# A change to a kernel

A Trainium2 kernel in Tile for eight cores. Each change is traced through the code before it is run; then its result is given, and at the end why.

## The inputs

From the reference program:

~~~python
kernel_name = 'mk_macaron_d1_jaxref_r4_16e6c2'
_drawn_inputs = setup_float32
def setup_float32(seed: int=0):
    np.random.seed(seed)
    _w = jnp.asarray
    def _L0_attn_setup():
        import jax, jax.numpy as jnp
        import numpy as np
        B, T, C = (4, 1024, 256)
        H = 16
        LS = 64
        EPS = 1e-06
        def rmsnorm(x, w):
            xf = x.astype(jnp.float32)
            y = xf * jax.lax.rsqrt(jnp.mean(xf * xf, axis=-1, keepdims=True) + EPS)
            return y.astype(x.dtype) * w
        key = jax.random.key(0)
        k1, k2, k3 = jax.random.split(key, 3)
        x = jax.random.normal(k1, (B, T, C), dtype=jnp.float32)
        w_qkv = jax.random.normal(k2, (C, 3 * C), dtype=jnp.float32) * (1.0 / np.sqrt(C))
        ln_w = jnp.ones((C,), dtype=jnp.float32)
        w_proj = jax.random.normal(k3, (C, C), dtype=jnp.float32) * (1.0 / np.sqrt(C))
        return {'x': x, 'w_qkv': w_qkv, 'ln_w': ln_w, 'w_proj': w_proj}
    _L0_attn_in = _L0_attn_setup()
    def _L0_ffn_setup():
        import jax, jax.numpy as jnp
        import numpy as np
        B, S, H = (4, 512, 256)
        E, K = (8, 2)
        I_R, I_S = (4 * H, 8 * H)
        CAP_FACTOR = 1.25
        SCALE = 1.0
        key = jax.random.key(0)
        ks = jax.random.split(key, 9)
        std = 0.02
        return {'x': jax.random.normal(ks[0], (B, S, H), jnp.float32), 'router_w': std * jax.random.normal(ks[1], (E, H), jnp.float32), 'rg': std * jax.random.normal(ks[2], (E, H, I_R), jnp.float32), 'ru': std * jax.random.normal(ks[3], (E, H, I_R), jnp.float32), 'rd': std * jax.random.normal(ks[4], (E, I_R, H), jnp.float32), 'sg': std * jax.random.normal(ks[5], (H, I_S), jnp.float32), 'su': std * jax.random.normal(ks[6], (H, I_S), jnp.float32), 'sd': std * jax.random.normal(ks[7], (I_S, H), jnp.float32)}
    _L0_ffn_in = _L0_ffn_setup()
    _d = {'L0_attn_x': _L0_attn_in['x'], 'L0_attn_w_qkv': _L0_attn_in['w_qkv'], 'L0_attn_ln_w': _L0_attn_in['ln_w'], 'L0_attn_w_proj': _L0_attn_in['w_proj'], 'L0_ffn_router_w': _L0_ffn_in['router_w'], 'L0_ffn_rg': _L0_ffn_in['rg'], 'L0_ffn_ru': _L0_ffn_in['ru'], 'L0_ffn_rd': _L0_ffn_in['rd'], 'L0_ffn_sg': _L0_ffn_in['sg'], 'L0_ffn_su': _L0_ffn_in['su'], 'L0_ffn_sd': _L0_ffn_in['sd']}
    _x0 = _d['L0_attn_x']
    _d['L0_attn_x'] = jax.random.normal(jax.random.fold_in(jax.random.key(0), 1), (2, 2048, 256), dtype=_x0.dtype)
    del _x0
    return _d
def setup_float32(seed=0):
    import zlib
    import numpy as np
    out = dict(_drawn_inputs(seed))
    spreads = {'L0_attn_ln_w': (1.0, 0.2)}
    factors = {'L0_ffn_router_w': 3.758, 'L0_ffn_rg': 3.293, 'L0_ffn_ru': 3.254, 'L0_ffn_rd': 3.248}
    for name, (base, spread) in spreads.items():
        noise = np.random.default_rng([zlib.crc32(name.encode()), seed]).standard_normal(out[name].shape)
        drawn = base * np.exp(spread * noise) if base else spread * noise
        out[name] = jnp.asarray(drawn.astype(out[name].dtype))
    for name, factor in factors.items():
        out[name] = (out[name] * factor).astype(out[name].dtype)
    return out
def setup_inputs():
    return {k: jnp.asarray(v).astype(jnp.bfloat16) for k, v in setup_float32(0).items()}
~~~

## The kernel

This version passes the check below.

~~~python
from contextlib import nullcontext
import numpy as np
import ml_dtypes
import concourse.bass as bass
from concourse import mybir
from concourse.replica_groups import get_cc_xor_peer_info
F32 = mybir.dt.float32
BF = mybir.dt.bfloat16
FH = mybir.dt.float16
I32 = mybir.dt.int32
U32 = mybir.dt.uint32
ALU = mybir.AluOpType
ACTF = mybir.ActivationFunctionType
AX = mybir.AxisListType.X
GROUPS = [list(range(8))]
CORE = ("core_a", "core_b", "hbm")
EPS_LN = 1e-5
EPS_ATT = 1e-6
EPS_MOE = float(np.finfo(np.float32).eps)
NEG = -1e30
def input_shard_spec():
    return {
        "L0_attn_x": ("core_a", ("core_b", "hbm"), None),
        "L0_ffn_rg": (CORE, None, None),
        "L0_ffn_ru": (CORE, None, None),
        "L0_ffn_rd": (CORE, None, None),
    }
def _constants():
    p = np.arange(128)
    e8 = np.arange(8)
    ident = np.eye(128, dtype=np.float32)
    tri2 = (p[:, None] <= p[None, :]).astype(np.float32) - 1.0 - 4096.0 * ident
    ones = np.ones((128, 128), np.float32)
    osel = np.zeros((128, 32), np.float32)
    for t in range(4):
        for e in range(8):
            osel[t * 8 + e, e * 4 + t] = 1.0
    before = np.zeros((128, 15, 4, 8), np.float32)
    for t1 in range(4):
        for e in range(8):
            for r in range(15):
                for t in range(4):
                    if 4 * (r - 7) + t1 < t:
                        before[t1 * 8 + e, r, t, e] = 1.0
    cb = np.concatenate([ident, tri2, ones, osel, before.reshape(128, 480)], axis=1).astype(ml_dtypes.bfloat16)
    q = p % 64
    causal1 = np.where(np.arange(64)[None, :] <= q[:, None], 0.0, NEG)
    causal = np.tile(causal1, (1, 8))
    basel = np.zeros((128, 8, 2, 64), np.float32)
    for k in range(64):
        basel[k, :, :, k] = 1.0
    for a in range(8):
        for h2 in range(2):
            basel[64 + 2 * a + h2, a, h2, :] = 1.0
            basel[80 + 2 * a + h2, a, h2, :] = 1.0
    caust = np.zeros((128, 128), np.float32)
    caust[0:64, :] = np.where(np.arange(64)[:, None] <= (np.arange(128) % 64)[None, :], 0.0, NEG)
    ca = np.concatenate([causal, basel.reshape(128, 1024), np.tile(caust, (1, 4))], axis=1).astype(
        ml_dtypes.bfloat16
    )
    hm = (p[:, None] // 16 == np.arange(8)[None, :]).astype(np.float32)
    hmask = np.repeat(hm, 64, axis=1)
    iota0 = np.broadcast_to(p[None, :].astype(np.float32), (128, 128))
    rowid = 32.0 * p[:, None] + np.arange(32)[None, :] - 2048.0
    ch = np.concatenate([ident, iota0, rowid, hmask], axis=1).astype(np.float16)
    scan = np.ones((32,), np.float32)
    scan[0] = 0.0
    ebase = np.tile(640.0 * e8, 4)
    cf = np.concatenate(
        [
            np.broadcast_to(scan[None, :], (128, 32)),
            np.broadcast_to(np.arange(5.0)[None, :], (128, 5)),
            np.broadcast_to(ebase[None, :], (128, 32)),
            np.broadcast_to(e8[None, :].astype(np.float32), (128, 8)),
            np.full((128, 8), -0.5),
            np.ones((128, 128)),
        ],
        axis=1,
    ).astype(np.float32)
    return [np.ascontiguousarray(a) for a in (cb, ca, ch, cf)]
def kernel(tc, ins, outs):
    nc = tc.nc
    x_in = ins["L0_attn_x"]
    out = outs[0]
    cb_np, ca_np, ch_np, cf_np = _constants()
    cb_d = nc.inline_tensor(cb_np, name="const_bf")
    ca_d = nc.inline_tensor(ca_np, name="const_at")
    ch_d = nc.inline_tensor(ch_np, name="const_h")
    cf_d = nc.inline_tensor(cf_np, name="const_f")
    with (
        tc.sbuf_pool(name="const", bufs=1) as cp,
        tc.sbuf_pool(name="wts", bufs=1) as wp,
        tc.sbuf_pool(name="per", bufs=1) as pp,
        tc.sbuf_pool(name="work", bufs=2) as wk,
        tc.psum_pool(name="ps", bufs=2) as ps,
    ):
        pid = nc.vector.partition_id()
        xb = pp.tile([128, 4, 256], BF, name="xb")
        xv = x_in[0].rearrange("(t p) c -> p t c", p=128)
        nc.sync.dma_start(out=xb[:, 0:2], in_=xv[:, 0:2])
        nc.sync.dma_start(out=xb[:, 2:4], in_=xv[:, 2:4])
        cb = cp.tile([128, cb_np.shape[1]], BF, name="cb")
        nc.scalar.dma_start(out=cb[:], in_=cb_d[:, :])
        cf = cp.tile([128, cf_np.shape[1]], F32, name="cf")
        nc.scalar.dma_start(out=cf[:], in_=cf_d[:, :])
        ch = cp.tile([128, ch_np.shape[1]], FH, name="ch")
        nc.scalar.dma_start(out=ch[:], in_=ch_d[:, :])
        ident = cb[:, 0:128]
        tri2 = cb[:, 128:256]
        ones = cb[:, 256:384]
        oselc = cb[0:32, 384:416]
        beforec = cb[0:32, 416:896]
        identh = ch[:, 0:128]
        iota0 = ch[:, 128:256]
        rowid = ch[:, 256:288]
        hmaskc = ch[:, 288:800]
        scanm = cf[:, 0:32]
        iota5 = cf[:, 32:37]
        ebase = cf[:, 37:69]
        iota8 = cf[:, 69:77]
        mhalf = cf[:, 77:85]
        onesf = cf[:, 85:213]
        rw = cp.tile([8, 256], BF, name="rw")
        nc.sync.dma_start(out=rw[:], in_=ins["L0_ffn_router_w"][:, :])
        lnw = cp.tile([128, 2], BF, name="lnw")
        nc.scalar.dma_start(out=lnw[:], in_=ins["L0_attn_ln_w"].rearrange("(k p) -> p k", p=128))
        w_sg = wp.tile([128, 2, 2048], BF, name="w_sg")
        w_su = wp.tile([128, 2, 2048], BF, name="w_su")
        w_sd = wp.tile([128, 16, 256], BF, name="w_sd")
        w_rg = wp.tile([128, 2, 1024], BF, name="w_rg")
        w_ru = wp.tile([128, 2, 1024], BF, name="w_ru")
        w_rd = wp.tile([128, 8, 256], BF, name="w_rd")
        w_qkv = wp.tile([128, 2, 768], BF, name="w_qkv")
        w_pr = wp.tile([128, 2, 256], BF, name="w_pr")
        ca = cp.tile([128, ca_np.shape[1]], BF, name="ca")
        causal = ca[:, 0:512]
        basel = ca[0:96, 512:1536].rearrange("p (a c) -> p a c", a=8)
        baser = ca[:, 1536:2048].rearrange("p (t c) -> p t c", t=4)
        sg_v = ins["L0_ffn_sg"].rearrange("(k p) i -> p k i", p=128)
        su_v = ins["L0_ffn_su"].rearrange("(k p) i -> p k i", p=128)
        for c in range(4):
            s = slice(c * 512, (c + 1) * 512)
            nc.sync.dma_start(out=w_sg[:, :, s], in_=sg_v[:, :, s])
            nc.sync.dma_start(out=w_su[:, :, s], in_=su_v[:, :, s])
        def hold(w, src):
            nc.gpsimd.tensor_copy(w[(slice(0, 1), 0, slice(0, 1))], src)
        def load_routed(src):
            for w, n in ((w_rg, "rg"), (w_ru, "ru"), (w_rd, "rd")):
                hold(w, src)
                nc.sync.dma_start(out=w[:], in_=ins["L0_ffn_" + n][0].rearrange("(k p) i -> p k i", p=128))
        def load_rest(src):
            hold(w_sd, src)
            nc.sync.dma_start(out=w_sd[:], in_=ins["L0_ffn_sd"].rearrange("(k p) i -> p k i", p=128))
            hold(w_qkv, src)
            nc.sync.dma_start(out=w_qkv[:], in_=ins["L0_attn_w_qkv"].rearrange("(k p) i -> p k i", p=128))
            hold(w_pr, src)
            nc.sync.dma_start(out=w_pr[:], in_=ins["L0_attn_w_proj"].rearrange("(k p) i -> p k i", p=128))
            nc.gpsimd.tensor_copy(ca[0:1, 0:1], src)
            nc.sync.dma_start(out=ca[:], in_=ca_d[:, :])
        scr = cp.tile([128, 1], F32, name="scr")
        zeros = cp.tile([128, 512], BF, name="zeros")
        nc.vector.memset(zeros[:], 0.0)
        def warm(n):
            wps = ps.tile([128, 512], F32, name="wps", tag="gu", bufs=6)
            for _ in range(n):
                nc.tensor.matmul(wps[:], zeros[:, 0:128], zeros[:], start=True, stop=True)
        nc.scalar.activation(scr[:], zeros[:, 0:1], ACTF.Silu)
        rwT = cp.tile([128, 2, 8], BF, name="rwT")
        rsum = cp.tile([128, 8], F32, name="rsum")
        osel = cp.tile([32, 4], BF, name="osel")
        before = cp.tile([32, 8, 32], BF, name="before")
        def router_setup():
            tp = ps.tile([128, 2, 8], BF, name="tp", tag="tp")
            for k in range(2):
                nc.tensor.transpose(tp[:, k, :], rw[:, k * 128 : (k + 1) * 128], ident[0:8, 0:8])
            nc.vector.tensor_copy(rwT[:], tp[:])
            rsp = ps.tile([128, 8], F32, name="rsp", tag="tp")
            for k in range(2):
                nc.tensor.matmul(rsp[:], ones, rwT[:, k, :], start=k == 0, stop=k == 1)
            nc.vector.tensor_copy(rsum[:], rsp[:])
        def core_setup():
            nc.vector.tensor_copy(osel[:], oselc[:, bass.ds(pid * 4, 4)])
            nc.vector.tensor_copy(
                before[:].rearrange("p c x -> p (c x)"), beforec[:, bass.ds((7 - pid) * 32, 256)]
            )
        iotaw = cp.tile([128, 128, 8], FH, name="iotaw")
        hmask = cp.tile([128, 2, 8, 64], FH, name="hmask")
        lnq = cp.tile([128, 2], F32, name="lnq")
        vbd = pp.tile([128, 4, 2, 8, 2, 17], FH, name="vbd")
        every = pp.tile([128, 4, 8, 256], BF, name="every")
        def late_setup():
            nc.vector.tensor_copy(iotaw[:], iota0.unsqueeze(2).broadcast_to((128, 128, 8)))
            with tc.issue_after(pows[-1].ins):
                nc.gpsimd.memset(vbd[:], 0.0)
                nc.gpsimd.memset(vbd[0:64, :, :, :, 0, 16:17], 1.0)
                nc.gpsimd.memset(vbd[64:128, :, :, :, 1, 16:17], 1.0)
            nc.gpsimd.memset(every[:], 0.0)
            nc.vector.tensor_tensor(lnq[:], lnw[:], lnw[:], ALU.mult)
            nc.vector.tensor_scalar(lnq[:], lnq[:], 0.25, None, ALU.mult)
            for k in range(2):
                nc.vector.tensor_scalar(
                    hmask[:, k].rearrange("p h c -> p (h c)"), hmaskc, lnq[:, k : k + 1], None, ALU.mult
                )
        pows = []
        pows_at = {}
        applied = {}
        pow_qk = {}
        last_v = {}
        def powm(out_ap, in_ap, n):
            with tc.high_priority():
                pows.append(nc.gpsimd.tensor_tensor(out_ap, in_ap, mhalf[:, 0:n], ALU.pow))
        def ln_stats(xt, mv, tiles):
            for t in tiles:
                st = wk.tile([128, 6], F32, name="st", tag="st", bufs=4)
                nc.vector.bn_stats(st[:], xt[:, t, :])
                nc.vector.bn_aggr(mv[:, t, :], st[:])
        def ln_rstd(mv, rstd, t0, n):
            ve = wk.tile([128, n], F32, name="ve", tag="ve%d" % n, bufs=4)
            nc.vector.tensor_scalar(ve[:], mv[:, t0 : t0 + n, 1], EPS_LN, None, ALU.add)
            powm(rstd[:, t0 : t0 + n], ve[:], n)
        def ln_apply(xt, xln, mv, rstd, t, eng):
            return eng.tensor_scalar(
                xln, xt[:, t, :], mv[:, t, 0:1], rstd[:, t : t + 1], ALU.subtract, ALU.mult
            )
        def transposed(xln, xlnT, t):
            tp = ps.tile([128, 2, 128], FH, name="tp", tag="tp")
            for k in range(2):
                nc.tensor.transpose(tp[:, k, :], xln[:, t, k * 128 : (k + 1) * 128], identh)
            nc.scalar.copy(xlnT[:, :, t * 128 : (t + 1) * 128], tp[:])
        def glu(w_g, w_u, k_it, rhsT, n, hT):
            for it in range(k_it):
                s = slice(it * 128, (it + 1) * 128)
                gu = ps.tile([128, 2, 256], F32, name="gu", tag="gu", bufs=6)
                for w, o in ((w_g, gu[:, 0, :n]), (w_u, gu[:, 1, :n])):
                    for k in range(2):
                        nc.tensor.matmul(o, w[:, k, s], rhsT[:, k, :n], start=k == 0, stop=k == 1)
                a = wk.tile([128, 512], F32, name="a", tag="silu", bufs=4)
                nc.scalar.activation(a[:, :n], gu[:, 0, :n], ACTF.Silu)
                nc.vector.tensor_tensor(hT[:, it, :n], gu[:, 1, :n], a[:, :n], ALU.mult)
        def ffn(layer, xt, xln, xlnT, mv, rstd, xraw=None, front=None, down_first=0):
            L = str(layer)
            rows = nc.dram_tensor("rows" + L, (128, 8, 1024), FH)
            eo = nc.dram_tensor("eo" + L, (8, 128, 1280), BF)
            b48 = (128, 4, 8)
            b248 = (128, 2, 4, 8)
            lg = wk.tile([128, 4, 8], F32, name="lg")
            mx = pp.tile([128, 4, 8], F32, name="mx", tag="mx")
            is01 = pp.tile([128, 2, 4, 8], F32, name="is01", tag="is01")
            selT = pp.tile([32, 128], BF, name="selT", tag="selT")
            selA = pp.tile([32, 8, 128], BF, name="selA", tag="selA")
            hS = pp.tile([128, 16, 512], BF, name="hS", tag="hS")
            xg = wk.tile([128, 5, 256], FH, name="xg")
            idx = wk.tile([128, 2, 4], I32, name="idx")
            wv = wk.tile([128, 2, 4], F32, name="wv")
            d = {}
            def router_logits():
                lp = ps.tile([128, 4, 8], F32, name="lp", tag="tp")
                for t in range(4):
                    ts = slice(t * 128, (t + 1) * 128)
                    for k in range(2):
                        src = xlnT if xraw is None else xraw
                        nc.tensor.matmul(lp[:, t, :], src[:, k, ts], rwT[:, k, :], start=k == 0, stop=k == 1)
                d["lp"] = lp
            def router_offset():
                mw = wk.tile([128, 4, 8], F32, name="mw")
                nc.vector.tensor_tensor(
                    mw[:], mv[:, :, 0:1].broadcast_to(b48), rsum[:].unsqueeze(1).broadcast_to(b48), ALU.mult
                )
                d["mw"] = mw
            def router_top2():
                if xraw is None:
                    nc.vector.tensor_copy(lg[:], d["lp"][:])
                else:
                    nc.vector.tensor_tensor(lg[:], d["lp"][:], d["mw"][:], ALU.subtract)
                mi = wk.tile([128, 4, 8], U32, name="mi")
                for t in range(4):
                    nc.vector.max(mx[:, t, :], lg[:, t, :])
                for t in range(4):
                    nc.vector.max_index(mi[:, t, :], mx[:, t, :], lg[:, t, :])
                nc.vector.tensor_tensor(
                    is01[:],
                    iota8.unsqueeze(1).unsqueeze(2).broadcast_to(b248),
                    mi[:, :, 0:2].rearrange("p t s -> p s t").unsqueeze(3).broadcast_to(b248),
                    ALU.is_equal,
                )
                sel = wk.tile([128, 4, 8], BF, name="sel")
                d["sel"] = sel
                nc.vector.tensor_tensor(sel[:], is01[:, 0], is01[:, 1], ALU.add)
            def selection_transposed():
                sel = d["sel"]
                sT = ps.tile([32, 128], F32, name="sT", tag="tp")
                nc.tensor.matmul(sT[:], sel[:].rearrange("p t e -> p (t e)"), ident, start=True, stop=True)
                nc.vector.tensor_copy(selT[:], sT[:])
            def send():
                with tc.collective(
                    replica_groups=GROUPS, shared_outs=[selA[:], rows[:, :, :]], sems=2, stream="sel"
                ) as cc:
                    inc = cc.remote_dma_broadcast_einops(
                        selA[:], selT[:], remote_sem=cc.sems[0], repeat="R p f -> S p R f"
                    )
                    inc2 = cc.remote_dma_broadcast_einops(
                        rows[:, :, :],
                        xln[:].rearrange("p t c -> p (t c)"),
                        remote_sem=cc.sems[1],
                        repeat="R p f -> S p R f",
                    )
                    cc.wait_inc(cc.sems[0], inc, acquire=[selA[:]])
                    cc.wait_inc(cc.sems[1], inc2, acquire=[rows[:, :, :]])
                if layer == 0:
                    load_routed(selA[0:1, 7, 0:1])
            def own_column():
                op = ps.tile([128, 8, 4], F32, name="op", tag="tp")
                for c in range(8):
                    nc.tensor.matmul(op[:, c, :], selA[:, c, :], osel[:], start=True, stop=True)
                own = wk.tile([128, 32], BF, name="own")
                nc.vector.tensor_copy(own[:], op[:].rearrange("p c t -> p (c t)"))
                d["own"] = own
            def own_places():
                own = d["own"]
                pp2 = ps.tile([128, 2, 32], F32, name="pp2", tag="tp")
                nc.tensor.matmul(pp2[:, 0, :], ones, own[:], start=True, stop=True)
                nc.tensor.matmul(pp2[:, 1, :], tri2, own[:], start=True, stop=True)
                scn = wk.tile([128, 32], F32, name="scn")
                nc.vector.tensor_tensor_scan(scn[:], scanm, pp2[:, 0, :], 0.0, ALU.mult, ALU.add)
                val = wk.tile([128, 32], I32, name="val")
                nc.vector.scalar_tensor_tensor(val[:], scn[:], 4095.0, pp2[:, 1, :], ALU.add, ALU.add)
                lo_i = wk.tile([128, 32], I32, name="lo_i")
                nc.vector.tensor_scalar(lo_i[:], val[:], 127, None, ALU.bitwise_and)
                hi = wk.tile([128, 32], I32, name="hi")
                nc.vector.tensor_scalar(hi[:], val[:], 7, None, ALU.arith_shift_right)
                lo = wk.tile([128, 32], FH, name="lo")
                nc.vector.tensor_copy(lo[:], lo_i[:])
                hoh = wk.tile([128, 5, 32], FH, name="hoh")
                b532 = (128, 5, 32)
                nc.vector.tensor_tensor(
                    hoh[:],
                    hi[:].unsqueeze(1).broadcast_to(b532),
                    iota5.unsqueeze(2).broadcast_to(b532),
                    ALU.is_equal,
                )
                rh = wk.tile([128, 5, 32], FH, name="rh")
                nc.vector.tensor_tensor(rh[:], hoh[:], rowid.unsqueeze(1).broadcast_to(b532), ALU.mult)
                d["lo"], d["rh"] = lo, rh
                d["lp2"] = ps.tile([128, 5], F32, name="lp2", tag="tp")
            def one_hot(jb):
                oh = wk.tile([128, 128, 8], FH, name="oh", tag="oh", bufs=4)
                nc.vector.tensor_tensor(
                    oh[:],
                    iotaw[:],
                    d["lo"][:, jb * 8 : jb * 8 + 8].unsqueeze(1).broadcast_to((128, 128, 8)),
                    ALU.is_equal,
                )
                d["oh", jb] = oh
            def place(jb):
                for j in range(8 * jb, 8 * jb + 8):
                    nc.tensor.matmul(
                        d["lp2"][:], d["oh", jb][:, :, j % 8], d["rh"][:, :, j], start=j == 0, stop=j == 31
                    )
            def fetch():
                lst = wk.tile([128, 5], I32, name="lst")
                nc.vector.tensor_scalar(lst[:], d["lp2"][:], 2048.0, None, ALU.add)
                rows_v = rows[:, :, :].rearrange("p c (t f) -> (p c t) f", t=4)
                for i in range(5):
                    nc.gpsimd.indirect_dma_start(
                        out=xg[:, i, :],
                        out_offset=None,
                        in_=rows_v,
                        in_offset=bass.IndirectOffsetOnAxis(ap=lst[:, i : i + 1], axis=0),
                    )
                if layer == 0:
                    load_rest(xg[0:1, 4, 0:1])
            ua = {}
            def pe(it, c0=0, n=512):
                s = slice(it * 128, (it + 1) * 128)
                if n == 256:
                    gu = ps.tile([128, 2, 256], F32, name="gu", tag="gu", bufs=6)
                    g, u = gu[:, 0, :], gu[:, 1, :]
                else:
                    g = ps.tile([128, 512], F32, name="g", tag="gu", bufs=6)[:]
                    u = ps.tile([128, 512], F32, name="u", tag="gu", bufs=6)[:]
                for w, o in ((w_sg, g), (w_su, u)):
                    for k in range(2):
                        nc.tensor.matmul(o, w[:, k, s], xlnT[:, k, c0 : c0 + n], start=k == 0, stop=k == 1)
                a = wk.tile([128, 512], F32, name="a", tag="silu", bufs=4)
                nc.scalar.activation(a[:, :n], g, ACTF.Silu)
                ua[it, c0] = (u, a)
            def mul(it, c0=0, n=512):
                u, a = ua.pop((it, c0))
                nc.vector.scalar_tensor_tensor(hS[:, it, c0 : c0 + n], u, 0.5, a[:, :n], ALU.mult, ALU.mult)
            def token_scale():
                ms = wk.tile([128, 4], F32, name="ms")
                nc.vector.tensor_tensor(ms[:], rstd[:], rstd[:], ALU.mult)
                nc.vector.tensor_tensor(ms[:], ms[:], mv[:, :, 1], ALU.mult)
                nc.vector.tensor_scalar(ms[:], ms[:], EPS_MOE, None, ALU.add)
                r2 = wk.tile([128, 4], F32, name="r2")
                powm(r2[:], ms[:], 4)
                d["r2"] = r2
            def combine_weights():
                r2 = d["r2"]
                if xraw is not None:
                    nc.vector.tensor_tensor(r2[:], r2[:], rstd[:], ALU.mult)
                dd = wk.tile([128, 4], F32, name="dd")
                nc.vector.tensor_tensor(dd[:], mx[:, :, 0], mx[:, :, 1], ALU.subtract)
                nc.vector.tensor_tensor(dd[:], dd[:], r2[:], ALU.mult)
                th = wk.tile([128, 4], F32, name="th")
                nc.scalar.activation(th[:], dd[:], ACTF.Tanh, scale=0.5)
                hw = wk.tile([128, 2, 4], F32, name="hw")
                d["th"], d["hw"] = th, hw
            def carry():
                cap = ps.tile([32, 128], F32, name="cap", tag="tp")
                for c in range(8):
                    nc.tensor.matmul(cap[:], before[:, c, :], selA[:, c, :], start=c == 0, stop=c == 7)
                d["cap"] = cap
            def token_places():
                th, hw = d["th"], d["hw"]
                nc.vector.tensor_scalar(hw[:, 0], th[:], 0.25, 0.25, ALU.mult, ALU.add)
                nc.vector.tensor_scalar(hw[:, 1], th[:], -0.25, 0.25, ALU.mult, ALU.add)
                car = wk.tile([32, 1], F32, name="car")
                nc.vector.tensor_reduce(car[:], d["cap"][:], AX, ALU.add)
                posT = wk.tile([32, 128], F32, name="posT")
                nc.vector.tensor_tensor_scan(posT[:], onesf[0:32, :], selT[:], car[:], ALU.mult, ALU.add)
                posh = wk.tile([32, 128], FH, name="posh")
                nc.vector.tensor_scalar(posh[:], posT[:], -1.0, 1000.0, ALU.add, ALU.min)
                d["posh"] = posh
            def token_index():
                pt2 = ps.tile([128, 32], FH, name="pt2", tag="tp")
                nc.tensor.transpose(pt2[:], d["posh"][:], identh[0:32, 0:32])
                po = wk.tile([128, 32], I32, name="po")
                nc.vector.tensor_copy(po[:], pt2[:])
                hio = wk.tile([128, 32], I32, name="hio")
                nc.vector.tensor_scalar(hio[:], po[:], 7, None, ALU.arith_shift_right)
                va = wk.tile([128, 4, 8], F32, name="va")
                nc.vector.tensor_scalar(va[:].rearrange("p t e -> p (t e)"), po[:], 640.0, None, ALU.is_lt)
                r1 = wk.tile([128, 32], F32, name="r1")
                nc.vector.scalar_tensor_tensor(r1[:], hio[:], -639.0, ebase, ALU.mult, ALU.add)
                va2 = wk.tile([128, 2, 4, 8], F32, name="va2")
                nc.vector.tensor_tensor(va2[:], is01[:], va[:].unsqueeze(1).broadcast_to(b248), ALU.mult)
                ro = wk.tile([128, 4, 8], F32, name="ro")
                nc.vector.scalar_tensor_tensor(
                    ro[:].rearrange("p t e -> p (t e)"), po[:], 5.0, r1[:], ALU.mult, ALU.add
                )
                vs = wk.tile([128, 2, 4], F32, name="vs")
                nc.vector.tensor_reduce(vs[:], va2[:], AX, ALU.add)
                rr = wk.tile([128, 2, 4, 8], F32, name="rr")
                nc.vector.tensor_tensor(rr[:], va2[:], ro[:].unsqueeze(1).broadcast_to(b248), ALU.mult)
                nc.vector.tensor_tensor(wv[:], d["hw"][:], vs[:], ALU.mult)
                idxf = wk.tile([128, 2, 4], F32, name="idxf")
                nc.vector.tensor_reduce(idxf[:], rr[:], AX, ALU.add)
                nc.vector.tensor_copy(idx[:], idxf[:])
            ordered = tc.manual_schedule(engines={mybir.EngineType.PE, mybir.EngineType.DVE})
            with ordered:
                if layer == 0:
                    start, normalise, transpose = front
                    start()
                    router_offset()
                    router_logits()
                    warm(3)
                    normalise()
                    router_top2()
                    transpose()
                    selection_transposed()
                    send()
                    core_setup()
                    pe(0)
                    late_setup()
                    pe(1)
                    token_scale()
                    mul(0)
                    own_column()
                    pe(2)
                    mul(1)
                    own_places()
                    pe(3)
                    one_hot(0)
                    one_hot(1)
                    mul(2)
                    pe(4)
                    place(0)
                    place(1)
                    one_hot(2)
                    one_hot(3)
                    mul(3)
                    pe(5)
                    place(2)
                    place(3)
                    mul(4)
                    fetch()
                    for it in range(6, 16):
                        pe(it)
                        mul(it - 1)
                        if it == 8:
                            carry()
                        if it == 9:
                            combine_weights()
                        if it == 10:
                            token_places()
                    mul(15)
                else:
                    half = [(it, 0, 256) for it in range(16)] + [(it, 256, 256) for it in range(16)]
                    done = [0, 0]
                    def ahead(n, lag=3):
                        for _ in range(n):
                            pe(*half[done[0]])
                            done[0] += 1
                            behind(lag)
                    def behind(lag):
                        while done[1] < done[0] - lag:
                            mul(*half[done[1]])
                            done[1] += 1
                    ahead(6)
                    router_logits()
                    ahead(2)
                    router_top2()
                    ahead(2, 4)
                    selection_transposed()
                    send()
                    token_scale()
                    ahead(4)
                    own_column()
                    behind(2)
                    ahead(1)
                    own_places()
                    ahead(1)
                    one_hot(0)
                    one_hot(1)
                    ahead(2)
                    place(0)
                    place(1)
                    one_hot(2)
                    one_hot(3)
                    ahead(2)
                    place(2)
                    place(3)
                    behind(2)
                    fetch()
                    ahead(4, 2)
                    carry()
                    combine_weights()
                    ahead(2, 2)
                    token_places()
                    ahead(6, 1)
                    behind(0)
            acc = {}
            def down(t):
                dp = ps.tile([128, 256], F32, name="dp", tag="gu", bufs=6)
                acc[t] = dp
                if xraw is not None:
                    nc.tensor.matmul(dp[:], ident, xt[:, t, :], start=True, stop=False)
                for k in range(16):
                    nc.tensor.matmul(
                        dp[:],
                        hS[:, k, t * 128 : (t + 1) * 128],
                        w_sd[:, k, :],
                        start=k == 0 and xraw is None,
                        stop=False,
                    )
            for t in range(down_first):
                down(t)
            token_index()
            wdiag = pp.tile([128, 4, 2, 128], FH, name="wdiag", tag="wdiag")
            for t in range(4):
                for i in range(2):
                    nc.gpsimd.tensor_scalar(wdiag[:, t, i, :], identh, wv[:, i, t : t + 1], None, ALU.mult)
            eos = pp.tile([128, 5, 256], BF, name="eos", tag="eos")
            chunks = ((0, 2), (2, 2), (4, 1))
            with tc.collective(
                replica_groups=GROUPS, shared_outs=[eo[:, :, :]], sems=len(chunks), stream="eo"
            ) as cc:
                for ch_, (i0, ni) in enumerate(chunks):
                    n = ni * 128
                    xgT = wk.tile([128, 2, 256], FH, name="xgT", tag="xgT")
                    tp = ps.tile([128, 2, 256], FH, name="tp", tag="tp")
                    for i in range(ni):
                        for k in range(2):
                            nc.tensor.transpose(
                                tp[:, k, i * 128 : (i + 1) * 128],
                                xg[:, i0 + i, k * 128 : (k + 1) * 128],
                                identh,
                            )
                    nc.scalar.copy(xgT[:, :, :n], tp[:, :, :n])
                    hR = wk.tile([128, 8, 256], BF, name="hR", tag="hR")
                    glu(w_rg, w_ru, 8, xgT, n, hR)
                    for i in range(ni):
                        ep = ps.tile([128, 256], F32, name="ep", tag="gu", bufs=6)
                        for k in range(8):
                            nc.tensor.matmul(
                                ep[:], hR[:, k, i * 128 : (i + 1) * 128], w_rd[:, k, :], start=k == 0, stop=k == 7
                            )
                        nc.scalar.copy(eos[:, i0 + i, :], ep[:])
                    fs = slice(i0 * 256, (i0 + ni) * 256)
                    inc = cc.remote_dma_broadcast_einops(
                        eo[:, :, fs],
                        eos[:, i0 : i0 + ni, :].rearrange("p i f -> p (i f)"),
                        remote_sem=cc.sems[ch_],
                        repeat="R p f -> S R p f",
                    )
                    cc.wait_inc(cc.sems[ch_], inc, acquire=[eo[:, :, fs]])
            eo_v = eo[:, :, :].rearrange("e p (i f) -> (e p i) f", f=256)
            def gather(t):
                yg = wk.tile([128, 2, 256], BF, name="yg", tag="yg", bufs=4)
                for i in range(2):
                    nc.gpsimd.indirect_dma_start(
                        out=yg[:, i, :],
                        out_offset=None,
                        in_=eo_v,
                        in_offset=bass.IndirectOffsetOnAxis(ap=idx[:, i, t : t + 1], axis=0),
                    )
                return yg
            def combine(t, yg):
                for i in range(2):
                    nc.tensor.matmul(acc[t][:], wdiag[:, t, i, :], yg[:, i, :], start=False, stop=i == 1)
                return acc[t]
            return gather, combine, down
        def attention(t, xp, xt, xnew, mv, rstd):
            xl = wk.tile([128, 1, 256], FH, name="xl", bufs=4)
            st = wk.tile([128, 6], F32, name="st", tag="st", bufs=4)
            with tc.issue_after(applied[t - 1].ins) if t >= 2 else nullcontext():
                nc.vector.bn_stats(st[:], xp[:])
            nc.vector.bn_aggr(mv[:, t, :], st[:])
            nc.scalar.copy(xt[:, t, :], xp[:])
            if t == 0:
                nc.scalar.activation(scr[:], mv[:, t, 0:1], ACTF.Exp, scale=0.0)
            ln_rstd(mv, rstd, t, 1)
            pows_at[t] = pows[-1]
            yield
            applied[t] = ln_apply(xt, xl[:, 0, :], mv, rstd, t, nc.vector)
            tp = ps.tile([128, 2, 128], FH, name="tp", tag="tp")
            for k in range(2):
                nc.tensor.transpose(tp[:, k, :], xl[:, 0, k * 128 : (k + 1) * 128], identh)
            xT = wk.tile([128, 2, 256], FH, name="xT", bufs=4)
            nc.scalar.copy(
                xT[:].rearrange("p k (g r c) -> p (k g) r c", g=2, r=2),
                tp[:].rearrange("p k (g c) -> p (k g) c", g=2).unsqueeze(2).broadcast_to((128, 4, 2, 64)),
            )
            yield
            qk = ps.tile([128, 512], F32, name="qk", tag="gu", bufs=6)
            for k in range(2):
                nc.tensor.matmul(qk[:], xT[:, k, 64:192], w_qkv[:, k, 0:512], start=k == 0, stop=k == 1)
            ssq = wk.tile([128, 2], F32, name="ssq", bufs=4)
            sqj = wk.tile([128, 256], BF, name="sqj", bufs=4)
            for i in range(2):
                nc.scalar.activation(
                    sqj[:], qk[:, i * 256 : (i + 1) * 256], ACTF.Square, accum_out=ssq[:, i : i + 1]
                )
            rqk = wk.tile([128, 2], F32, name="rqk", bufs=4)
            nc.vector.tensor_scalar(ssq[:], ssq[:], 1.0 / 256, EPS_ATT, ALU.mult, ALU.add)
            powm(rqk[:], ssq[:], 2)
            pow_qk[t] = pows[-1]
            vp = ps.tile([128, 2, 256], F32, name="vp", tag="gu", bufs=6)
            for g in range(2):
                for k in range(2):
                    last_v[t] = nc.tensor.matmul(
                        vp[:, g, :],
                        xT[:, k, g * 128 : (g + 1) * 128],
                        w_qkv[:, k, 512:768],
                        start=k == 0,
                        stop=k == 1,
                    )
            if t == 0:
                warm(2)
            vb = t
            vv = vp[:].rearrange("p g (a h d) -> p (g a) h d", h=2, d=16)
            for hp in range(2):
                r = slice(64 * hp, 64 * hp + 64)
                nc.scalar.copy(
                    vbd[r, vb, :, :, hp, 0:16].rearrange("p g a d -> p (g a) d"), vv[r, :, hp, :]
                )
            yield
            qkn = wk.tile([128, 512], FH, name="qkn", bufs=3)
            nc.vector.tensor_scalar(qkn[:, 0:256], qk[:, 0:256], rqk[:, 0:1], None, ALU.mult)
            nc.scalar.activation(qkn[:, 256:512], qk[:, 256:512], ACTF.Copy, scale=rqk[:, 1:2])
            tq = ps.tile([128, 4, 128], FH, name="tq", tag="tp")
            for i in range(4):
                nc.tensor.transpose(tq[:, i, :], qkn[:, i * 128 : (i + 1) * 128], identh)
            qkT = wk.tile([128, 4, 128], FH, name="qkT", bufs=4)
            nc.scalar.copy(qkT[:], tq[:])
            yield
            kbd = wk.tile([128, 2, 2, 8, 64], FH, name="kbd", bufs=3)
            for k, gs, eng in ((0, slice(0, 2), nc.vector), (1, slice(0, 2), nc.vector)):
                shape = (128, gs.stop - gs.start, 8, 64)
                eng.tensor_tensor(
                    kbd[:, k, gs],
                    qkT[:, 2 + k, :].rearrange("p (g c) -> p g c", g=2)[:, gs].unsqueeze(2).broadcast_to(shape),
                    hmask[:, k].unsqueeze(1).broadcast_to(shape),
                    ALU.mult,
                )
            nm = wk.tile([128, 16], F32, name="nm", bufs=4)
            for k in range(2):
                S = ps.tile([128, 512], F32, name="S", tag="gu", bufs=6)
                nc.tensor.matmul(S[:], ident, causal, start=True, stop=False, skip_group_check=True)
                for g in range(2):
                    nc.tensor.matmul(
                        S[64 * g : 64 * g + 64, :],
                        qkT[:, k, 64 * g : 64 * g + 64],
                        kbd[:, k, g].rearrange("p h c -> p (h c)"),
                        start=False,
                        stop=True,
                        skip_group_check=True,
                    )
                nc.vector.tensor_reduce(
                    nm[:, 8 * k : 8 * k + 8], S[:].rearrange("p (h c) -> p h c", c=64), AX, ALU.max, negate=True
                )
            yield
            nmb = wk.tile([128, 2, 16], BF, name="nmb", bufs=4)
            nc.vector.tensor_copy(nmb[:, 0, :], nm[:])
            nc.vector.tensor_tensor(nmb[:, 1, :], nm[:], nmb[:, 0, :], ALU.subtract)
            nt = ps.tile([128, 128], F32, name="nt", tag="tp")
            nc.tensor.matmul(
                nt[64:96, :], nmb[:].rearrange("p a h -> p (a h)"), ident, start=True, stop=True
            )
            nc.scalar.copy(baser[64:96, t, :], nt[64:96, :])
            PT = wk.tile([128, 8, 128], FH, name="PT", bufs=3)
            for k in range(2):
                ST = ps.tile([128, 4, 128], F32, name="ST", tag="gu", bufs=6)
                for a in range(4):
                    for g in range(2):
                        nc.tensor.matmul(
                            ST[:, a, 64 * g : 64 * g + 64],
                            kbd[:, k, g, 2 * a : 2 * a + 2, :].rearrange("p h c -> p (h c)"),
                            qkT[:, k, 64 * g : 64 * g + 64],
                            start=a == 0 and g == 0,
                            stop=False,
                            skip_group_check=True,
                        )
                for a in range(4):
                    nc.tensor.matmul(
                        ST[:, a, :], basel[:, 4 * k + a, :], baser[0:96, t, :], start=False, stop=True,
                        skip_group_check=True,
                    )
                nc.scalar.activation(PT[:, 4 * k : 4 * k + 4, :], ST[:], ACTF.Exp)
            yield
            if t == 3:
                nc.scalar.activation(scr[:], PT[:, 0, 0:1], ACTF.Silu)
                warm(2)
            yp = ps.tile([128, 8, 34], F32, name="yp", tag="gu", bufs=6)
            for a in range(8):
                for g in range(2):
                    nc.tensor.matmul(
                        yp[64 * g : 64 * g + 64, a, :],
                        PT[:, a, 64 * g : 64 * g + 64],
                        vbd[:, vb, g, a].rearrange("p h d -> p (h d)"),
                        start=True,
                        stop=True,
                    )
            ypv = yp[:].rearrange("p a (h d) -> p (a h) d", h=2)
            rec = wk.tile([128, 16], F32, name="rec", bufs=4)
            nc.vector.reciprocal(rec[:], ypv[:, :, 16])
            y = wk.tile([128, 16, 16], FH, name="y", bufs=4)
            nc.vector.tensor_tensor(
                y[:], ypv[:, :, 0:16], rec[:].unsqueeze(2).broadcast_to((128, 16, 16)), ALU.mult
            )
            yield
            if t >= 2:
                warm(2)
            ty = ps.tile([128, 2, 128], FH, name="ty", tag="tp")
            yf = y[:].rearrange("p h d -> p (h d)")
            for k in range(2):
                nc.tensor.transpose(ty[:, k, :], yf[:, k * 128 : (k + 1) * 128], identh)
            yT = wk.tile([128, 2, 128], FH, name="yT", bufs=4)
            nc.scalar.copy(yT[:], ty[:])
            op = ps.tile([128, 256], F32, name="op", tag="gu", bufs=6)
            for k in range(2):
                nc.tensor.matmul(op[:], yT[:, k, :], w_pr[:, k, :], start=k == 0, stop=k == 1)
            nc.vector.tensor_tensor(xnew[:, t, :], op[:], xt[:, t, :], ALU.add)
            yield
        def pipeline(gens, skew):
            live = [True] * len(gens)
            step = 0
            while any(live):
                for i, g in enumerate(gens):
                    if live[i] and step >= i * skew:
                        try:
                            next(g)
                        except StopIteration:
                            live[i] = False
                step += 1
        x1 = pp.tile([128, 4, 256], F32, name="x1")
        x2 = pp.tile([128, 4, 256], F32, name="x2")
        x3 = pp.tile([128, 4, 256], BF, name="x3")
        xln = [pp.tile([128, 4, 256], FH, name="xln%d" % i) for i in range(2)]
        xlnT = [pp.tile([128, 2, 512], FH, name="xlnT%d" % i) for i in range(2)]
        mv = [pp.tile([128, 4, 2], F32, name="mv%d" % i) for i in range(3)]
        rstd = [pp.tile([128, 4], F32, name="rstd%d" % i) for i in range(3)]
        xraw = pp.tile([128, 2, 512], BF, name="xraw")
        def start():
            warm(5)
            for h in range(2):
                ln_stats(xb, mv[0], range(2 * h, 2 * h + 2))
                ln_rstd(mv[0], rstd[0], 2 * h, 2)
            for t in range(4):
                tp = ps.tile([128, 2, 128], BF, name="tp", tag="tp")
                for k in range(2):
                    nc.tensor.transpose(tp[:, k, :], xb[:, t, k * 128 : (k + 1) * 128], ident)
                nc.scalar.copy(xraw[:, :, t * 128 : (t + 1) * 128], tp[:])
                if t % 2 == 1:
                    warm(3)
            router_setup()
            warm(3)
        def normalise0():
            for t in range(4):
                ln_apply(xb, xln[0][:, t, :], mv[0], rstd[0], t, nc.vector)
        def transposed0():
            for t in range(4):
                transposed(xln[0], xlnT[0], t)
        gather0, combine0, down0 = ffn(0, xb, xln[0], xlnT[0], mv[0], rstd[0], xraw, (start, normalise0, transposed0))
        x1p = {}
        yg0 = {t: gather0(t) for t in range(2)}
        with tc.manual_schedule(engines={mybir.EngineType.PE}):
            for t in range(3):
                down0(t)
            x1p[0] = combine0(0, yg0[0])
            down0(3)
            x1p[1] = combine0(1, yg0[1])
        def middle(t):
            if t >= 2:
                with tc.issue_after(pows_at[t - 2].ins), tc.issue_after(last_v[t - 2].ins):
                    x1p[t] = combine0(t, gather0(t))
            xp = x1p[t]
            yield from attention(t, xp, x1, x2, mv[1], rstd[1])
            ln_stats(x2, mv[2], [t])
            ln_rstd(mv[2], rstd[2], t, 1)
            yield
            ln_apply(x2, xln[1][:, t, :], mv[2], rstd[2], t, nc.vector)
            transposed(xln[1], xlnT[1], t)
        pipeline([middle(t) for t in range(4)], 1)
        gather1, combine1, down1 = ffn(1, x2, xln[1], xlnT[1], mv[2], rstd[2], down_first=2)
        ov = out.rearrange("b s c -> (b s) c").rearrange("(r t p) c -> p t r c", r=8, p=128)
        with tc.collective(replica_groups=GROUPS, shared_outs=[every[:]], sems=4, stream="out") as cc:
            ygs = [gather1(t) for t in range(4)]
            for t in range(4):
                if t >= 2:
                    down1(t)
                xp = combine1(t, ygs[t])
                nc.vector.tensor_tensor(x3[:, t, :], xp[:], x2[:, t, :], ALU.add)
            for arm in tc.SwitchCoreId([mybir.EngineType.Pool], n=256):
                rank = arm.logical % 8
                peer = get_cc_xor_peer_info(arm.logical, rank, node_id_4=arm.node_id_4)
                for t in range(4):
                    cc.remote_dma(
                        every[:, t, rank, :],
                        x3[:, t, :],
                        remote_sem=cc.sems[t],
                        pid=peer.peer_pid,
                        routing_id=peer.peer_routing_id,
                        dma_engine_mask=peer.peer_dma_mask,
                    )
                if rank == 0:
                    total = 0
                    for r in range(8):
                        src = get_cc_xor_peer_info(arm.logical + r, r, node_id_4=arm.node_id_4)
                        total += src.peer_dma_mask.bit_count()
                    for t in range(4):
                        cc.wait_inc(cc.sems[t], total, acquire=[every[:, t]])
            for t in range(4):
                nc.sync.dma_start(out=ov[:, t], in_=every[:, t])
~~~

## The check

Each version is built for the chip and then run in the instruction-level simulator with its race detector on. The run must end, and the outputs must be finite and agree with the reference within bounds. A version can fail by a data race, a semaphore race, a deadlock, NaN or inf, wrong values, a read of memory that it has not written, or a refusal by the build. The simulator fills memory that was never written with NaN and refuses most reads of bytes that still belong to an earlier tile. Tile gives a tile its slot at its first write; tiles of one tag take their slots in the order in which the code first writes them, while other ready work may be reordered; a deadlock over slots is found when the kernel is built.

## Change 1, to the kernel above

~~~diff
--- before.py
+++ after.py
@@ -194,7 +194,6 @@
                 nc.gpsimd.memset(vbd[:], 0.0)
                 nc.gpsimd.memset(vbd[0:64, :, :, :, 0, 16:17], 1.0)
                 nc.gpsimd.memset(vbd[64:128, :, :, :, 1, 16:17], 1.0)
-            nc.gpsimd.memset(every[:], 0.0)
             nc.vector.tensor_tensor(lnq[:], lnw[:], lnw[:], ALU.mult)
             nc.vector.tensor_scalar(lnq[:], lnq[:], 0.25, None, ALU.mult)
             for k in range(2):
@@ -236,7 +235,8 @@
                         nc.tensor.matmul(o, w[:, k, s], rhsT[:, k, :n], start=k == 0, stop=k == 1)
                 a = wk.tile([128, 512], F32, name="a", tag="silu", bufs=4)
                 nc.scalar.activation(a[:, :n], gu[:, 0, :n], ACTF.Silu)
-                nc.vector.tensor_tensor(hT[:, it, :n], gu[:, 1, :n], a[:, :n], ALU.mult)
+                last = nc.vector.tensor_tensor(hT[:, it, :n], gu[:, 1, :n], a[:, :n], ALU.mult)
+            return last
         def ffn(layer, xt, xln, xlnT, mv, rstd, xraw=None, front=None, down_first=0):
             L = str(layer)
             rows = nc.dram_tensor("rows" + L, (128, 8, 1024), FH)
@@ -579,7 +579,7 @@
                             )
                     nc.scalar.copy(xgT[:, :, :n], tp[:, :, :n])
                     hR = wk.tile([128, 8, 256], BF, name="hR", tag="hR")
-                    glu(w_rg, w_ru, 8, xgT, n, hR)
+                    last = glu(w_rg, w_ru, 8, xgT, n, hR)
                     for i in range(ni):
                         ep = ps.tile([128, 256], F32, name="ep", tag="gu", bufs=6)
                         for k in range(8):
@@ -595,6 +595,10 @@
                         repeat="R p f -> S R p f",
                     )
                     cc.wait_inc(cc.sems[ch_], inc, acquire=[eo[:, :, fs]])
+            if layer == 0:
+                with tc.issue_after(last.ins):
+                    for t in range(4):
+                        nc.vector.memset(every[:, t], 0.0)
             eo_v = eo[:, :, :].rearrange("e p (i f) -> (e p i) f", f=256)
             def gather(t):
                 yg = wk.tile([128, 2, 256], BF, name="yg", tag="yg", bufs=4)
@@ -825,11 +829,11 @@
         pipeline([middle(t) for t in range(4)], 1)
         gather1, combine1, down1 = ffn(1, x2, xln[1], xlnT[1], mv[2], rstd[2], down_first=2)
         ov = out.rearrange("b s c -> (b s) c").rearrange("(r t p) c -> p t r c", r=8, p=128)
+        for t in range(2, 4):
+            down1(t)
         with tc.collective(replica_groups=GROUPS, shared_outs=[every[:]], sems=4, stream="out") as cc:
             ygs = [gather1(t) for t in range(4)]
             for t in range(4):
-                if t >= 2:
-                    down1(t)
                 xp = combine1(t, ygs[t])
                 nc.vector.tensor_tensor(x3[:, t, :], xp[:], x2[:, t, :], ALU.add)
             for arm in tc.SwitchCoreId([mybir.EngineType.Pool], n=256):
~~~

### Trace

1. The hunks in order.
- Hunk 1 (`late_setup`): removes `nc.gpsimd.memset(every[:], 0.0)`. It touches `every`, a tile of `pp`, [128, 4, 8, 256] bf16, 16 KiB per partition.
- Hunk 2 (`glu`): names the product instruction `last` and returns it. It touches no buffer.
- Hunk 3 (`ffn`): binds `last = glu(...)` in the chunk loop.
- Hunk 4 (`ffn`): for layer 0, four Vector memsets of `every[:, t]` inside `tc.issue_after(last.ins)`, after the "eo" collective.
- Hunk 5: `down1(2)` and `down1(3)` move from inside the "out" collective's loop to before it. They touch `dp` tiles of PSUM tag "gu" (6 slots), `hS` and `w_sd`.

2. Hunk 1: who needs `every` zeroed? Readers: `nc.sync.dma_start(out=ov[:, t], in_=every[:, t])` on every core. Writers: `cc.remote_dma(every[:, t, rank, :], x3[:, t, :], ...)`, with the peer taken from `arm.logical` and `rank`, so the eight cores write to the core of rank 0. On ranks 1 to 7 nothing remote lands, and the output DMA there reads only what the memset wrote. Without any memset those seven cores would read NaN. The zeros are therefore needed; step 3 checks whether the new memsets write all of them.

3. Hunk 4, coverage. Trips t = 0, 1, 2, 3 write `every[:, t]`, each [128, 8, 256], 2048 elements of bf16 per partition. Four times 2048 is 8192 elements, the whole 16 KiB row on all 128 partitions. The guard `layer == 0` is true once, in the call that makes `gather0`, and that call is traced long before the output DMAs. Every byte is written before its first read in program order. The condition depends on no core id, so all eight cores do it.

4. Hunk 4, names and legality. `every` is bound in `kernel` by `pp.tile` before `ffn` is called, so the closure finds it. Vector writes SBUF and the dtype is bf16 with unit step, which is legal. In `glu`, `k_it` is 8, so `last` is bound after it = 7 when `return last` runs. In `ffn` the chunk loop runs for (0,2), (2,2), (4,1), so after it `last` is the product of the third chunk, it = 7. Does the object have `.ins`? `applied[t - 1].ins` is used on the return of a Vector `tensor_scalar` and `pows[-1].ins` on that of a `tensor_tensor` call, so the same kind of handle is in use. In layer 1 `last` is bound and unused.

5. Hunk 4, the ordering edge. `issue_after` adds a NoSync edge from each instruction traced on the engine of `last`, here Vector, and the memsets are on Vector. Can it make a cycle? `last` reads `gu` and `a` and writes `hR`; none depends on `every`. The memsets read nothing. Later Vector work such as `bn_stats` in `attention` does not feed `last` of layer 0. The edges run one way and no cycle forms. The edge being NoSync is harmless, because no data passes from `last` to the memset.

6. Hunk 4, the remote race. Could a fast core write core 0's `every` before core 0's memset, now later and on another engine, has landed? The "out" collective declares `shared_outs=[every[:]]`; peers wait for its ready signals, and Tile tracks accesses to `every` by tile history and generates all semaphores. The memset is an earlier access to that same tile, so the entry of the collective has it as a predecessor whether Pool or Vector made it. Moving it to Vector turns a Pool-side dependency into a cross-engine wait that Tile emits. The memset is traced before the `with tc.collective(... stream="out")` line, so the dependency exists. Were the ready signals not tied to it, the zero write could overwrite a peer's rows; but `issue_after`'s exemption concerns only its own NoSync edge, which ties an instruction to `last`, and not data dependencies. The race question closes on `shared_outs=[every[:]]` following the memset.

7. Could that ready signal, sitting in an in-order queue, now block something that the memset needs? The memset needs only Vector's queue up to `last` of layer 0. `last` needs layer 0's `xg`, which needs the "sel" exchange. Each core's layer-0 sends precede its own layer-0 `glu` in the dependency graph, and none of those sends waits for "out". A scheduler that places the ready signal after its predecessor keeps a consistent order on all cores, which run the same program. No cross-core ring of waits appears.

8. Neighbours of the new memsets on Vector: before them `last`, after them the attention work for t = 0. They share no bytes with these. Memsets of 2048 elements may delay `bn_stats`, which is time only. On Pool the removed memset stood after the three `vbd` memsets, which stay within their own `issue_after(pows[-1].ins)`. The removed line carried no written wait or increment.

9. Does the later first write of `every` change its slot? `pp` has `bufs=1` and `every` has its own tag by name, with one tile. No other tile waits for that slot and the size is the same. `x3` and `xln` have their own tags.

10. Hunk 5, slots of "gu". In `ffn(1, ..., down_first=2)`, `down(0)` and `down(1)` take two of six slots and keep them until `combine1(0)` and `combine1(1)` and the following `tensor_tensor` into `x3`. The chunk loop then cycles `gu` and `ep` tiles through four slots; each is released once Silu and the product, or the scalar copy, has read it. After the third chunk all four are releasable without help from `combine1`. Now `down1(2)` and `down1(3)` take two of them: four live accumulators in six slots. The last first writes of the tag are these two, in code order, after the last `ep`. A deadlock would need a "gu" tile first written between `down1(3)` and `combine1(0)`; the only such lines are the gathers, which write `yg` in SBUF. No deadlock over slots.

11. Hunk 5, accumulation. `xraw` is None in layer 1, so `start=k == 0 and xraw is None` is true at k = 0, and k = 1 to 15 add. `combine1` adds two with `start=False`, the last with `stop=True`. Four groups are open at once; does one start clear another's bits? The Trainium skill's PSUM page says a first matmul clears the whole 2 KiB bank on the quadrants it writes. Each `dp` is 1 KiB padded to one bank, so the four groups lie in four banks and leave each other's bits alone.

12. Hunk 5, reads. `hS` of layer 1 is complete after `behind(0)`, and columns 256 to 511 for t = 2, 3 come from the second half of `half`. `w_sd` was loaded in layer 0. Both are written before, and Tile orders the reads. `acc[2]` and `acc[3]` are set before `combine1(2)` and `combine1(3)` look them up, so no KeyError arises. Each `down1(t)` is still called once: t = 0, 1 by `down_first`, t = 2, 3 by the new loop.

13. Values: `x3[:, t, :]` is the same sum, and `total` and the four semaphores of "out" are unchanged. Neither the sender masks nor the waits are altered.

14. Weighing: no fault was met. The riskiest new access is the later Vector memset of `every` against peers' remote writes on core 0; it closes on `shared_outs=[every[:]]` in the collective traced after the memset. The slot count (four held of six) and the complete coverage of `every` also hold. The forecast is that this version passes.

Verdict before the run: it passes the check (chance of passing: 88 in 100).

### Result

The version passed the check.

## Why change 1 passed

A near version read memory that it had not written, or went out of bounds:

~~~text
concourse.bass_interp.WorkerFailure: Worker process crashed during simulation: 2 (exit code 1), 3 (exit code 1), 4 (exit code 1), 5 (exit code 1), 6 (exit code 1), 8 (exit code 1)
Worker 2 raised RuntimeError: Attempt to read data for sbuf tensor every_153 (id: 31) accessed memory that's uninitialized
(The other workers' errors are in this exception's `raised`, and on stderr.)
~~~

From that version to this one:

~~~diff
--- before.py
+++ after.py
@@ -236,5 +236,6 @@
                 a = wk.tile([128, 512], F32, name="a", tag="silu", bufs=4)
                 nc.scalar.activation(a[:, :n], gu[:, 0, :n], ACTF.Silu)
-                nc.vector.tensor_tensor(hT[:, it, :n], gu[:, 1, :n], a[:, :n], ALU.mult)
+                last = nc.vector.tensor_tensor(hT[:, it, :n], gu[:, 1, :n], a[:, :n], ALU.mult)
+            return last
         def ffn(layer, xt, xln, xlnT, mv, rstd, xraw=None, front=None, down_first=0):
             L = str(layer)
@@ -579,5 +580,5 @@
                     nc.scalar.copy(xgT[:, :, :n], tp[:, :, :n])
                     hR = wk.tile([128, 8, 256], BF, name="hR", tag="hR")
-                    glu(w_rg, w_ru, 8, xgT, n, hR)
+                    last = glu(w_rg, w_ru, 8, xgT, n, hR)
                     for i in range(ni):
                         ep = ps.tile([128, 256], F32, name="ep", tag="gu", bufs=6)
@@ -595,4 +596,8 @@
                     )
                     cc.wait_inc(cc.sems[ch_], inc, acquire=[eo[:, :, fs]])
+            if layer == 0:
+                with tc.issue_after(last.ins):
+                    for t in range(4):
+                        nc.vector.memset(every[:, t], 0.0)
             eo_v = eo[:, :, :].rearrange("e p (i f) -> (e p i) f", f=256)
             def gather(t):
@@ -825,9 +830,9 @@
         gather1, combine1, down1 = ffn(1, x2, xln[1], xlnT[1], mv[2], rstd[2], down_first=2)
         ov = out.rearrange("b s c -> (b s) c").rearrange("(r t p) c -> p t r c", r=8, p=128)
+        for t in range(2, 4):
+            down1(t)
         with tc.collective(replica_groups=GROUPS, shared_outs=[every[:]], sems=4, stream="out") as cc:
             ygs = [gather1(t) for t in range(4)]
             for t in range(4):
-                if t >= 2:
-                    down1(t)
                 xp = combine1(t, ygs[t])
                 nc.vector.tensor_tensor(x3[:, t, :], xp[:], x2[:, t, :], ALU.add)
~~~

The easiest thing to break is the initial contents of `every`. Every core runs `nc.sync.dma_start(out=ov[:, t], in_=every[:, t])`, but `cc.remote_dma` sends each core's `x3[:, t, :]` to the peer given by `get_cc_xor_peer_info(arm.logical, rank, ...)`, which is the core of rank 0. On the other seven cores nothing remote lands, so the output DMA reads only what a local write put there.

The change removes `nc.gpsimd.memset(every[:], 0.0)`. What keeps it right is `nc.vector.memset(every[:, t], 0.0)` for t = 0 to 3 under `if layer == 0:`. The four writes of 2048 elements per partition make the whole 8192, on every core.

The near version lacks both the old memset and these new lines, and its message is "Attempt to read data for sbuf tensor every_153 ... accessed memory that's uninitialized". The message names only the tensor, but the output DMA is the only line that reads `every`, so it is the refused read. Six workers are listed as crashed where seven cores lack a local write; the message does not say why one is missing. The other lines that differ only name `last` and move `down1(2)` and `down1(3)`, and none of them touches `every`.

The rule comes from the check and the message: a `dma_start` that reads unwritten SBUF is refused. On rank 0 the memset must also land before peers' pushes. It is traced before the collective that declares `shared_outs=[every[:]]`, and the run reported no race.

The trace in hindsight. The forecast was right, for the right cause. Steps 2 and 3 decided it: the seven cores that receive nothing need a local write, and the four memsets cover all 8192 elements per partition. One statement is false. Step 7 says that each core's layer-0 sends precede its own layer-0 `glu`; that holds for the "sel" sends, but each "eo" send reads `eos`, which is computed from the `hR` that `glu` writes, so it comes after its chunk's `glu`. The step's conclusion needs only the "sel" sends, since `last` waits for no "eo" data. Step 2 is inexact where it says "those seven cores would read NaN": in the near version's run the read was refused as uninitialized. Step 7 rests on a guess about where the scheduler places the ready signal, and step 6 on how the builder ties that signal to the memset; neither is printed. The pass settles both for the simulator, as neither a deadlock nor a race was reported. Timing on a chip is not run.

To carry over. When the initial memset of a receive buffer is moved or removed, check which cores the remote writes actually reach, and that every other core that reads the buffer still writes all of it locally, before the collective that shares it.
